# A change to a kernel

A Trainium2 kernel in raw Bass. Each change is traced through the code before it is run; then its result is given, and at the end why.

## The kernel

This version passes the check below. Parts that the changes do not touch are left out, as marked.

~~~python
from collections import deque
from contextlib import ExitStack
import numpy as np
import concourse.bass as bass
from concourse import mybir
ALU = mybir.AluOpType
ACT = mybir.ActivationFunctionType
AX = mybir.AxisListType
F32 = mybir.dt.float32
F16 = mybir.dt.float16
I32 = mybir.dt.int32
U32 = mybir.dt.uint32
NBT = 16
D = 256
EPS = 1e-5
NT0 = 47
NT1 = 127
# ... lines 18 to 23 stand in the diff
          (("k1", 256), ("v1r", 256), ("r1", 256), ("o1", 256), ("fr", 256), ("fk", 1024)),
          (("q2", 512), ("kv2", 1024)),
          (("r0", 16), ("sg", 128), ("su", 128), ("gw", 32)))
WCOLS = {}
WIDTH = []
for _i, _piece in enumerate(PIECES):
    _at = 0
    for _n, _w in _piece:
        WCOLS[_n] = (_i, _at, _w)
        _at += _w
    WIDTH.append(_at)
VEC = ["w1_b", "v1_b", "cw0", "cw1", "cw2", "Dss", "g1", "b1", "td", "tf", "mk", "mv", "mr", "g2", "b2",
       "gx", "bx", "gl", "bl"]
# ... lines 37 to 43 stand in the diff
ROWS = ["w2_b", "bo", "br", "gb"]
class Engine:
    def __init__(self, sem, chained):
        self.q, self.sem, self.n, self.seen, self.chained = [], sem, 0, {}, chained
    def wait(self, *handles):
        for sem, value in handles:
            if self.seen.get(id(sem), 0) < value:
                self.seen[id(sem)] = value
                self.q.append((sem, value))
    def __call__(self, fn, *a, w=(), sig=True, free=False, **kw):
# ... lines 54 to 56 left out
        if sig:
            self.n += 1
            self.q.append((fn, a, kw, self.sem, 1))
        else:
            self.q.append((fn, a, kw, None, 0))
        return (self.sem, self.n)
    def dma(self, fn, out, in_, lane, w=(), **kw):
        self.wait(*w)
        if lane.n:
            self.wait((lane.sem, lane.n))
        lane.n += 16
        self.q.append((fn, (out, in_), kw, lane.sem, 16))
        return (lane.sem, lane.n)
    def gather(self, fn, out, src, idx, lane, w=()):
        self.wait(*w)
        if lane.n:
# ... lines 73 to 78 stand in the diff
        if lane.n:
            self.wait((lane.sem, lane.n))
        lane.n += 16
        def run(eng):
            at = eng.value_load(index, min_val=0, max_val=most)
            eng.dma_start(out, src[bass.ds(at * size, size), :]).then_inc(lane.sem, 16)
        self.q.append((run,))
        return (lane.sem, lane.n)
    def copy_at(self, index, most, size, out, src, w=()):
        self.wait(*w)
        self.n += 1
        def run(eng):
            at = eng.value_load(index, min_val=0, max_val=most)
            eng.tensor_copy(out, src[:, bass.ds(at * size, size)]).then_inc(self.sem, 1)
        self.q.append((run,))
        return (self.sem, self.n)
    def emit(self, eng):
        for item in self.q:
            if len(item) == 1:
                item[0](eng)
            elif len(item) == 2:
                eng.wait_ge(item[0], item[1])
            else:
                fn, a, kw, sem, n = item
# ... lines 103 to 105 left out
class Lane:
    def __init__(self, sem):
        self.sem, self.n = sem, 0
class Slots:
    def __init__(self, items):
        self.q = deque((i, ()) for i in items)
    def get(self):
        return self.q.popleft()
    def put(self, item, *handles):
        self.q.append((item, handles))
def pipeline(items, every=1):
    live, items, n = [], deque(items), 0
    while items or live:
        if items and n % every == 0:
            live.append(items.popleft())
        live = [g for g in live if next(g, "end") != "end"]
        n += 1
def build(nc, ins, out):
    with ExitStack() as ctx:
        nsem = [0]
        def sem():
            nsem[0] += 1
            return ctx.enter_context(nc.semaphore(f"s{nsem[0]}"))
        T = Engine(sem(), False)
        V = Engine(sem(), True)
        A = Engine(sem(), False)
        G = Engine(sem(), True)
        S = Engine(sem(), False)
# ... lines 134 to 137 left out
        def alloc(n):
            at = top[0]
            top[0] += (n + 15) // 16 * 16
            assert top[0] <= limit[0], top[0]
            return arena[:, at:at + n]
        def view(ap, off, dims, p0=0, p1=128):
            base = ap[p0:p1, off:off + 1]
            return bass.AP(tensor=base.tensor, offset=base.offset, ap=[list(base.ap[0])] + [list(d) for d in dims])
        def barrier():
            marks = [(e.sem, e.n) for e in (T, V, A, G)]
            for e in (T, V, A, G, S):
                e.wait(*marks)
        def mm(o, l, r, start, stop, w=(), sig=False):
            return T(t.matmul, o, l, r, start=start, stop=stop, w=w, sig=sig, skip_group_check=True)
        def tr(o, i, idn, w=(), sig=False):
            return T(t.transpose, o, i, idn, w=w, sig=sig)
        def sbc(e, n):
            return e[:, n:n + 1]
        X = alloc(16 * D)
        XT = alloc(2 * 2048)
# ... lines 158 to 172 left out
        def wcol(name, kc, c0=0, n=None):
            i, at, width = WCOLS[name]
# ... lines 175 to 179 left out
        def cc(name, i=0, n=None):
            at, width = CST[name]
            return cst[:, at + i:at + i + (width - i if n is None else n)]
        def row(name, dims, n=0):
            return view(rows, D * ROWS.index(name) + n, dims)
        ident = cc("ident")
        xv = ins["x"].rearrange("(g b t) f -> g t b f", g=4, b=4)
        cv = ins["ctx"].rearrange("(g b t) f -> g t b f", g=4, b=4)
        def load_w(i):
            return S.dma(s.dma_start, view(W[i], 0, [[WIDTH[i], 2], [1, WIDTH[i]]]), ins[f"w{i}"].rearrange("(k p) n -> p k n", p=128), Lane(sem()))
        h_abc = S.dma(s.dma_start, abc[:, 0:96], ins["abc"], Lane(sem()))
        h_vec = S.dma(s.dma_start, vec[:, 0:2 * len(VEC)], ins["vec"], Lane(sem()))
        h_cst = S.dma(s.dma_start, cst, ins["cst"], Lane(sem()))
        h_x, h_w = [], [None] * 5
        for g in range(4):
            h_x.append(S.dma(s.dma_start, view(X, g * 1024, [[256, 4], [1, 256]]), xv[g], Lane(sem())))
            if g == 0:
                h_w[0] = load_w(0)
        h_rows = S.dma(s.dma_start, rows, ins["rows"], Lane(sem()))
        for e in (T, V, A, G):
            e.wait(h_cst)
        ps = Slots(range(8))
        def bank(i):
            return banks[i][:, :]
        def layernorm(src, dst, nb, w=(), act=False):
            st, sw = stats.get()
            V.wait(*w, *sw)
            for b in range(nb):
                V(v.bn_stats, st[:, 6 * b:6 * b + 6], src(b), free=b > 0)
            for b in range(nb):
                V(v.bn_aggr, st[:, 24 + 2 * b:26 + 2 * b], st[:, 6 * b:6 * b + 6], free=b > 0)
            ve = view(st, 25, [[2, nb]])
            h = V(v.tensor_scalar, st[:, 32:32 + nb], ve, EPS, None, ALU.add)
            hp = G(p.tensor_tensor, st[:, 40:40 + nb], st[:, 32:32 + nb], cc("mhalf", 0, nb), ALU.pow, w=[h])
            yield
            V.wait(hp)
            for b in range(nb):
                h = V(v.tensor_scalar, dst(b), src(b), st[:, 24 + 2 * b:25 + 2 * b], st[:, 40 + b:41 + b],
                      ALU.subtract, ALU.mult, free=b > 0)
            stats.put(st, h)
            return h
        def to_feature(src, w, nb=4, nk=2):
            got = []
# ... lines 223 to 239 left out
        kd = nc.dram_tensor("kd", [256, 256], F32, kind="Internal").ap()
# ... lines 241 to 257 left out
        h_kd = S.dma(s.dma_start, kd.rearrange("(m c) j -> c m j", m=2), view(K, 0, [[256, 2], [1, 256]]), Lane(sem()), w=[hk])
# ... lines 259 to 264 left out
        lanes = [Lane(sem()) for _ in range(5)]
        def load_toeplitz(q):
            tb, tw = mP.get()
            src = bass.AP(tensor=kd.tensor, offset=q * 16 * 256, ap=[[1, 128], [256, 16], [1, 128]])
            return tb, S.dma(s.dma_start, view(tb, 0, [[128, 16], [1, 128]]), src, lanes[q % 5], w=[h_kd, *tw])
        toeplitz = deque(load_toeplitz(q) for q in range(5))
        def phase_a(g):
# ... lines 272 to 275 left out
            xs = [XT[:, kc * 2048 + g * 512:kc * 2048 + g * 512 + 512] for kc in range(2)]
# ... lines 277 to 293 left out
            ys = []
            for j in range(3):
                for m, cb, h in cbs:
                    if j == 0:
                        y, yw = cy.get()
# ... lines 299 to 303 left out
            done = []
            for (m, cb, _), (_, y, y4, h) in zip(cbs, ys):
                convbuf.put(cb, h)
                y2, yw = cy.get()
# ... lines 308 to 310 left out
            ys = done
# ... lines 312 to 321 left out
        pipeline([phase_a(g) for g in range(4)])
# ... lines 323 to 349 left out
        pipeline([state_space(q) for q in range(16)])
        for i in (1, 4, 2):
            h_w[i] = load_w(i)
        h_late = [S.dma(s.dma_start, view(wo2, 0, [[256, 4], [1, 256]]), ins["wo2"].rearrange("(k p) n -> p k n", p=128), Lane(sem())),
                  S.dma(s.dma_start, view(wfv, 0, [[256, 8], [1, 256]]), ins["wfv"].rearrange("(k p) n -> p k n", p=128), Lane(sem())),
                  S.dma(s.dma_start, wsd, ins["wsd"], Lane(sem())),
                  S.dma(s.dma_start, b2r[0:16, :], ins["b2"], Lane(sem()))]
# ... lines 357 to 359 left out
        def phase_b(g):
# ... lines 361 to 365 left out
            hb = G(p.tensor_tensor, xg.rearrange("p (b f) -> p b f", b=4), xg.rearrange("p (b f) -> p b f", b=4), row("w2_b", [[0, 4], [1, 256]]), ALU.add, w=[h_rows, h_x[g], h_xt[g]])
            yield
            T.wait(hz)
            for b2 in range(2):
# ... lines 370 to 375 left out
                xx = X[:, g * 1024 + b2 * 512:g * 1024 + b2 * 512 + 512]
# ... lines 377 to 382 left out
        pipeline([phase_b(g) for g in range(4)])
# ... lines 384 to 386 left out
        yg = Slots([held[:, i * 256:(i + 1) * 256] for i in range(8)])
        lg, pr, mi, idf, sm1 = (held[:, at:at + n] for at, n in ((0, 256), (256, 256), (512, 128), (640, 32), (672, 64)))
        OH = held[:, 736:992].bitcast(F16)
        xd0 = nc.dram_tensor("xd0", [2048, 256], F32, kind="Internal").ap()
        h_xd = []
# ... lines 392 to 403 left out
        h_sel = S.dma(s.dma_start, sel, ins["sel"], Lane(sem()))
        clane = [Lane(sem()) for _ in range(2)]
# ... lines 406 to 437 left out
        def pre_c(g):
            c = C[g]
            cb, hc = c["ctx"]
            xg = xrow(g)
            for kc, bk, h in to_feature(lambda b, kc: xg(b)[:, kc * 128:kc * 128 + 128], [h_x1[g]]):
                hx = A(a.activation, XT[:, kc * 2048 + g * 512:kc * 2048 + g * 512 + 512], bank(bk), ACT.Copy, w=[h])
# ... lines 444 to 457 left out
            T.wait(hx, hct, h_w[1])
# ... lines 459 to 579 left out
        def choose_c(g):
            h_xd.append(S.dma(s.dma_start, xd0[512 * g:512 * g + 512, :].rearrange("(c p) f -> p c f", p=128), view(X, g * 1024, [[256, 4], [1, 256]]), Lane(sem()), w=[h_x1[g]]))
# ... lines 582 to 602 left out
            C[g]["oh"] = V(v.tensor_tensor, view(OH, 128 * g, [[16, 8], [1, 16]]), view(idf, 8 * g, [[1, 8], [0, 16]]), view(cc("iota"), 0, [[0, 8], [1, 16]]), ALU.is_equal)
# ... lines 604 to 623 left out
        def nothing():
            yield
        for g in range(2):
            load_c(g)
        for _ in pre_c(0):
            pass
        pre, post, es, slot = None, None, None, [0]
# ... lines 631 to 655 left out
        for _ in post:
            pass
        for _ in post_c(3):
# ... lines 659 to 661 left out
        tri16 = alloc(64).bitcast(F16)
        ones16 = alloc(64).bitcast(F16)
        def route(E, KK, NT, OH, oh_h, keep, spare, big, o):
# ... lines 665 to 672 left out
            V(v.tensor_copy, tri16, cc("tri"))
            V(v.tensor_copy, ones16, cc("ones"), free=True)
            hm = V(v.tensor_copy, view(iok, 0, [[KK, 128], [1, KK]]), view(cc("iota"), 0, [[1, 128], [0, KK]]), free=True)
            b1, w1 = ps.get()
            b2, w2 = ps.get()
            T.wait(hm, oh_h, *w1, *w2)
# ... lines 679 to 685 left out
            V(v.tensor_copy, view(o["cs"], 0, ec), view(bank(b2), 0, [[1, E], [E, 16]]), w=[h2])
            V(v.tensor_copy, view(o["t16"], 0, ec), view(cc("later"), 0, [[0, E], [1, 16]]))
            V(v.tensor_tensor_scan, o["ex"], o["t16"], o["cs"], 0.0, ALU.mult, ALU.add)
            yield
            V(v.tensor_tensor, view(o["t16"], 0, ec), view(o["ex"], 15, [[16, E], [0, 16]]), view(cc("iota128"), 0, [[0, E], [1, 16]]), ALU.is_gt)
            V(v.tensor_tensor, o["ex"], o["ex"], o["cs"], ALU.subtract)
            V(v.tensor_reduce, o["ti"], view(o["t16"], 0, ec), AX.X, ALU.add)
            h1 = V(v.tensor_tensor_scan, o["te"], cc("ones", 0, E), o["ti"], 0.0, ALU.mult, ALU.add)
# ... lines 694 to 696 left out
            V(v.tensor_tensor, o["ti"], o["te"], o["ti"], ALU.subtract)
            ex3 = view(o["ex"], 0, [[1, 16], [16, E]])
            V(v.scalar_tensor_tensor, ex3, view(o["ti"], 0, [[0, 16], [1, E]]), 128.0, ex3, ALU.mult, ALU.add)
            hb = V(v.tensor_tensor, ex3, view(bank(b1), 0, [[E, 16], [1, E]]), ex3, ALU.add, w=[h])
# ... lines 701 to 705 left out
            V(v.tensor_tensor, view(big, 0, [[KK * E, 16], [E, KK], [1, E]]), view(OH, 0, [[KK * E, 16], [E, KK], [1, E]]), view(o["ex"], 0, [[1, 16], [0, KK], [16, E]]), ALU.mult)
# ... lines 707 to 709 left out
            pi, ti, hl = o["posi"].bitcast(I32), o["pos"].bitcast(I32), o["hl"].bitcast(F16)
# ... lines 711 to 716 left out
            o["hexp"] = V(v.tensor_scalar, o["exp"].bitcast(I32), bank(b3)[:, 128:128 + NT], float(E - 1), None, ALU.min, w=[h3])
# ... lines 718 to 750 left out
        for _ in route(16, 2, NT0, OH, h, alloc, alloc, r["big"], r):
# ... lines 752 to 761 left out
        wring = Slots([alloc(ROW0) for _ in range(5)])
        xring = Slots([alloc(256) for _ in range(5)])
        xtr = Slots([alloc(256) for _ in range(2)])
        hr = Slots([XT[:, 2048:3072], XT[:, 3072:4096], alloc(1024)])
        yr = Slots([alloc(256) for _ in range(3)])
        wl = [Lane(sem()) for _ in range(8)]
        xl = [Lane(sem()) for _ in range(8)]
        yl = [Lane(sem()) for _ in range(3)]
        G.wait(r["h"], *h_xd)
        S.wait(r["hexp"])
        exps, gidx = r["exp"].bitcast(I32), r["gidx"].bitcast(I32)
        wbank = ins["bank0"]
        h_ys, first = [], []
        def tile0(i):
            wt, ww = wring.get()
            hw = S.dma_at(exps[0:1, i:i + 1], 15, 128, wt, wbank, wl[i % 5], w=[*ww, *first[i - 1:i]])
            xt_, xw = xring.get()
            hx = G.gather(p.indirect_dma_start, xt_, xd0, gidx[:, i:i + 1], xl[i % 5], w=xw)
# ... lines 780 to 784 left out
            T.wait(hx, *bw)
# ... lines 786 to 788 left out
            xt2, xw = xtr.get()
# ... lines 790 to 793 left out
            hb, hbw = hr.get()
            for mg in range(2):
                bk, bw = ps.get()
                T.wait(*bw)
                hs = []
# ... lines 799 to 823 left out
            yb, yw = yr.get()
# ... lines 825 to 830 left out
        pipeline([tile0(i) for i in range(NT0)])
        for e in (T, V, A, G):
            e.wait(*h_ys[-3:])
        G.wait(*h_ys)
        barrier()
        cl = [Lane(sem()) for _ in range(8)]
        posi = posi0.bitcast(I32)
        def comb0(g):
            got = {}
# ... lines 840 to 847 left out
            hx = []
            for b2 in range(2):
# ... lines 850 to 854 left out
                xx = X[:, g * 1024 + b2 * 512:g * 1024 + b2 * 512 + 512]
# ... lines 856 to 858 left out
            for kk in range(2):
                for b in range(4):
                    buf, hb = got[b, kk]
                    xx = X[:, (4 * g + b) * 256:(4 * g + b) * 256 + 256]
# ... lines 863 to 870 left out
        XN = Slots([alloc(2 * 516) for _ in range(2)])
# ... lines 872 to 889 left out
            V(v.tensor_scalar, view(dec, 512 * m + 1, [[128, 4], [1, 127]]), view(cc("ones"), 0, [[0, 4], [1, 127]]), sbc(sm2, 2 + m), None, ALU.mult)
        for _ in range(2):
# ... lines 892 to 894 left out
        def affine(src, hs, gn, bn):
            xn, xw = XN.get()
# ... lines 897 to 900 left out
        def phase_e(g):
            xg = lambda b: X[:, (4 * g + b) * 256:(4 * g + b) * 256 + 256]
            yield from comb0(g)
            xb, xw = xnb.get()
# ... lines 905 to 924 left out
            for m in range(2):
# ... lines 926 to 942 left out
                s1, w1 = sa.get()
                s2, w2 = sbb.get()
# ... lines 945 to 970 left out
            xb, xw = xnb.get()
# ... lines 972 to 996 left out
            for b2 in range(2):
# ... lines 998 to 1002 left out
                t_, tw = th.get()
                h2 = A(a.activation, t_, bank(bk), ACT.Tanh, scale=0.5, w=[h, *tw])
                ps.put(bk, h2)
                ths.append((t_, h2))
# ... lines 1007 to 1009 left out
            for b2 in range(2):
                bk, bw = ps.get()
                T.wait(*bw)
                for b in range(2):
                    for m in range(8):
                        h = mm(bank(bk)[:, b * 256:(b + 1) * 256], kb[:, m * 512 + (2 * b2 + b) * 128:m * 512 + (2 * b2 + b) * 128 + 128], wfv[:, m * 256:m * 256 + 256], m == 0, m == 7, sig=(b == 1 and m == 7))
                t_, h2 = ths[b2]
                h3 = V(v.scalar_tensor_tensor, t_, t_, 1.0, bank(bk), ALU.add, ALU.mult, w=[h, h2])
                ps.put(bk, h3)
                xx = X[:, g * 1024 + b2 * 512:g * 1024 + b2 * 512 + 512]
                h3 = V(v.scalar_tensor_tensor, xx, t_, 0.5, xx, ALU.mult, ALU.add, w=[hxx])
                th.put(t_, h3)
            kk_.put(kb, h)
            yield
            yield from layernorm(xg, xg, 4)
            yield
        pipeline([phase_e(g) for g in range(4)], every=2)
# ... lines 1027 to 1042 stand in the diff
        LT = Slots([alloc(2048) for _ in range(2)])
        qT = Slots([alloc(2048) for _ in range(2)])
        kl = Slots([alloc(2048) for _ in range(2)])
        kx = Slots([alloc(512) for _ in range(3)])
        V2 = Slots([alloc(2 * 520) for _ in range(3)])
        rp = Slots([alloc(1024) for _ in range(2)])
        sb = Slots([alloc(512) for _ in range(5)])
        pt = Slots([alloc(512) for _ in range(3)])
# ... lines 1051 to 1053 left out
        clane2 = [Lane(sem())]
        for _ in range(3):
            b, _w = V2.get()
            h = G(p.memset, view(b, 64, [[65, 16], [1, 1]]), 1.0)
            V2.put(b, h)
        F = [dict() for _ in range(4)]
        FB = [dict() for _ in range(16)]
        def pre_f(g):
            c = F[g]
            xg = xrow(g)
            cb, cw = ctxb.get()
            hc = S.dma(s.dma_start, view(cb, 0, [[256, 4], [1, 256]]), cv[g], clane2[0], w=cw)
            xb, xw = xnb.get()
# ... lines 1067 to 1075 left out
            cg = lambda b: cb[:, b * 256:(b + 1) * 256]
# ... lines 1077 to 1101 left out
        def keys_f(g, b):
# ... lines 1103 to 1109 left out
            V(v.tensor_tensor, view(rb, 0, [[64, 8], [1, 64]]), view(bank(bk), 0, [[64, 8], [1, 64]]), view(cc("cos"), 0, [[0, 8], [1, 64]]), ALU.mult, w=[h, *rw], free=True)
            h = V(v.tensor_tensor, view(rb, 512, [[64, 8], [32, 2], [1, 32]]), view(bank(bk), 32, [[64, 8], [-32, 2], [1, 32]]), view(cc("sin"), 0, [[0, 8], [32, 2], [1, 32]]), ALU.mult, free=True)
            ps.put(bk, h)
            hr = G(p.tensor_tensor, rb[:, 0:512], rb[:, 0:512], rb[:, 512:1024], ALU.add, w=[h])
# ... lines 1114 to 1116 left out
            for src in range(2):
                bk, bw = ps.get()
                T.wait(*bw)
                at = 1024 - 1024 * src
# ... lines 1121 to 1130 left out
            T.wait(hr, *bw)
# ... lines 1132 to 1137 left out
        def block_f(g, b, r_):
# ... lines 1139 to 1165 left out
            for j in range(2):
                hd = 2 * (2 * (r_ % 2) + j) + r_ // 2
                o_ = bank(pb[hd // 4][0])[:, (hd % 4) * 65:(hd % 4) * 65 + 65]
                for sc in range(2):
                    h = mm(o_, b2[:, j * 256 + sc * 128:j * 256 + sc * 128 + 128], vb[:, 520 * sc + hd * 65:520 * sc + hd * 65 + 65], sc == 0, sc == 1, sig=(j == 1 and sc == 1))
            pt.put(b2, h)
            if r_ == 3:
                V2.put(vb, h)
                o, ow = oc2.get()
                V.wait(h, *ow)
                for i in range(2):
                    V(v.reciprocal, m_[:, 16 + 4 * i:20 + 4 * i], view(bank(pb[i][0]), 64, [[65, 4]]))
                    ho = V(v.tensor_tensor, view(o, 256 * i, [[64, 4], [1, 64]]), view(bank(pb[i][0]), 0, [[65, 4], [1, 64]]), view(m_, 16 + 4 * i, [[1, 4], [0, 64]]), ALU.mult)
                    ps.put(pb[i][0], ho)
                sm.put(m_, ho)
                c["o"], c["ho"] = o, ho
# ... lines 1182 to 1239 stand in the diff
            o = c["o"]
            bk, bw = ps.get()
            T.wait(c["ho"], *bw)
            for m in range(4):
                h = tr(bank(bk)[:, m * 128:(m + 1) * 128], o[:, m * 128:(m + 1) * 128], ident, sig=(m == 3))
            oc2.put(o, h)
            ot, tw = oT2.get()
            hot = A(a.activation, ot, bank(bk), ACT.Copy, w=[h, *tw])
# ... lines 1248 to 1251 left out
            for m in range(4):
                h = mm(bank(bk)[:, 0:256], ot[:, m * 128:(m + 1) * 128], wo2[:, m * 256:(m + 1) * 256], m == 0, m == 3, sig=(m == 3))
# ... lines 1254 to 1257 left out
            h = yield from layernorm(lambda _b: xg, lambda _b: xg, 1)
            yield
            if b == 3:
                yield from choose_f(g, h)
                yield
        items = [pre_f(0)] + [nothing() for _ in range(7)] + [keys_f(0, 0)] + [nothing() for _ in range(4)]
        last = None
        for g in range(4):
            for b in range(4):
# ... lines 1267 to 1270 left out
                    n = 4 * g + b + 1
                    blocks.insert(0, keys_f(n // 4, n % 4))
                if b == 0 and g < 3:
                    blocks.insert(2, pre_f(g + 1))
                items += blocks
                last = (g, b)
        pipeline(items + [nothing() for _ in range(3)] + [post_f(*last)])
# ... lines 1278 to 1338 stand in the diff
            yield
            bk, bw = ps.get()
            T.wait(h, hw, *bw)
            for u in range(2):
                for j in range(2):
                    h = mm(bank(bk)[0:I, u * 128:(u + 1) * 128], wt[:, (2 * u + j) * I:(2 * u + j) * I + I], xt2[:, j * 128:(j + 1) * 128], j == 0, j == 1, sig=(u == 1 and j == 1))
            xtr.put(xt2, h)
            hb, hbw = hr.get()
            h = A(a.activation, hb[0:I, 0:128], bank(bk)[0:I, 0:128], ACT.Silu, w=[h, *hbw])
            yield
            h = V(v.tensor_tensor, hb[0:I, 0:128], bank(bk)[0:I, 128:256], hb[0:I, 0:128], ALU.mult, w=[h], free=True)
            ps.put(bk, h)
            yield
            bk, bw = ps.get()
            h = mm(bank(bk)[:, 0:256], hb[0:I, 0:128], wt[0:I, 4 * I:4 * I + 256], True, True, w=[h, *bw], sig=True)
            if I == 128:
                wring.put(wt, h)
            else:
# ... lines 1357 to 1367 stand in the diff
            for name in ("sg", "su"):
                bk, bw = ps.get()
                T.wait(*bw)
                for kc in range(2):
                    h = mm(bank(bk), wcol(name, kc), XT[:, kc * 2048 + g * 512:kc * 2048 + g * 512 + 512], kc == 0, kc == 1, sig=(kc == 1))
                bks.append(bk)
            s_, sw = sh.get()
            h = A(a.activation, s_, bank(bks[0]), ACT.Silu, w=[h, *sw])
            hs = V(v.tensor_tensor, s_, bank(bks[1]), s_, ALU.mult, w=[h], free=True)
            ps.put(bks[0], hs)
            ps.put(bks[1], hs)
            yield
            for b in range(4):
                c = 4 * g + b
                bk, bw = ps.get()
                h = mm(bank(bk)[:, 0:256], s_[:, b * 128:b * 128 + 128], wsd, True, True, w=[hs, *bw, *h_late], sig=True)
# ... lines 1384 to 1445 stand in the diff
            yield
        pipeline([comb1(c) for c in range(16)])
        S.wait(*h_out)
        block = ctx.enter_context(nc.Block())
        @block.sync
        def _(e):
            S.emit(e)
# ... lines 1453 to 1462 left out
        def _(e):
            G.emit(e)
def constants():
    c = np.zeros((128, NC), np.float32)
    def put(name, val):
        at, w = CST[name]
        c[:, at:at + w] = val
    r = np.arange(128)
    put("ident", np.eye(128))
    put("tri", r[:, None] < r[None, :])
    put("ones", 1.0)
    put("iota", r[None, :])
    put("iota128", 128.0 * np.arange(16)[None, :])
    put("tok", r[:, None] + 128.0 * np.arange(16)[None, :])
    put("part", r[:, None])
    even = (r // 16) % 2 == 0
    put("mask", np.stack([even, ~even], 1) / 16.0)
    put("mhalf", -0.5)
    put("less", (np.arange(4)[None, :] < np.arange(4)[:, None]).reshape(1, 16))
    put("later", (np.arange(16) > 0)[None, :])
# ... lines 1483 to 1488 stand in the diff
    r = np.arange(128)
    lines = (r[:, None] % 32 == np.arange(4)[None, :])[:, :, None].repeat(128, 2).reshape(128, 512)
    halves = np.broadcast_to(np.arange(32)[None, :] < 16, (128, 32))
    return np.concatenate([lines, halves, ~halves], 1).astype(np.float32)
def kernel(**inputs):
    import concourse.bacc as bacc
    from concourse.bass_utils import run_bass_kernel_spmd as run
    I = {k: np.asarray(x) for k, x in inputs.items()}
    cat = lambda xs: np.ascontiguousarray(np.concatenate(xs, 1))
    pieces = [
        [I["L0_attn_w1_w"].T, I["L0_attn_v1_w"].T, I["L0_attn_w2_w"].T],
        [I["L0_xattn_Wq"].T, I["L0_xattn_Wk"].T, I["L0_xattn_Wv"].T, I["L0_xattn_Wo"].T],
        [I["L1_attn_Wk"], I["L1_attn_Wv"], I["L1_attn_Wr"], I["L1_attn_Wo"], I["L1_attn_Wfr"], I["L1_attn_Wfk"]],
        [I["L1_xattn_Wq"], I["L1_xattn_Wkv"]],
        [I["L0_ffn_Wr"], I["L1_ffn_shared_w_gate"], I["L1_ffn_shared_w_up"], I["L1_ffn_gate_weight"].T]]
    col = lambda x: x.reshape(2, 128).T
    cw = I["L0_attn_conv_w"]
    vec = cat([col(x) for x in (
        I["L0_attn_w1_b"], I["L0_attn_v1_b"], cw[:, 0, 0], cw[:, 0, 1], cw[:, 0, 2], I["L0_attn_D_ssm"],
        I["L1_attn_ln1_g"], I["L1_attn_ln1_b"], I["L1_attn_time_decay"], I["L1_attn_time_first"],
        I["L1_attn_mix_k"], I["L1_attn_mix_v"], I["L1_attn_mix_r"], I["L1_attn_ln2_g"], I["L1_attn_ln2_b"],
# ... lines 1510 to 1531 left out
~~~

## The check

Each version is built for the chip and then run in the instruction-level simulator with its race detector on. The run must end, and the outputs must be finite and agree with the reference within bounds. A version can fail by a data race, a semaphore race, a deadlock, NaN or inf, wrong values, a read of memory that it has not written, or a refusal by the build. The simulator fills memory that was never written with NaN and refuses most reads of bytes that still belong to an earlier tile. The race detector takes semaphore waits and drains, with what follows from them, as order. Queue order serves between TensorE's matmuls and transposes, except in the row-tile case below; on another engine it does not order a compute instruction's write after an earlier compute instruction's read, whatever the distance. It also counts as data races, when nothing orders them, two engines on one PSUM bank and 32-partition quadrant, reads included; two matmuls from different row tiles of one tiling mode into one bank and quadrant; and two Pool instructions in which different Q7 cores both read or both write the same 16 partitions, the cores being counted from each operand's start partition. A wait on an engine's compute instruction covers its earlier compute instructions. Most reads of SBUF or PSUM bytes last written under another tensor's name are refused, padding included.

## Change 1, to the kernel above

~~~diff
--- before.py
+++ after.py
@@ -18,6 +18,7 @@
 NTA = 31
 ROW0 = 2048 + 2048 + 8
 ROW1 = 256 + 256 + 256
+ROWX = 258
 ROWA = 128 + 128 + 256
 PIECES = ((("w1", 256), ("v1", 256), ("w2", 256)),
           (("q0", 256), ("k0", 256), ("v0", 256), ("o0", 256)),
@@ -37,7 +38,7 @@
 CST = {}
 _at = 0
 for _n, _w in (("ident", 128), ("tri", 128), ("ones", 128), ("iota", 128), ("iota128", 16), ("tok", 16),
-               ("part", 1), ("mask", 2), ("mhalf", 16), ("less", 16), ("later", 16), ("cos", 64), ("sin", 64)):
+               ("part", 1), ("mask", 2), ("mhalf", 16), ("less", 16), ("later", 16), ("cos", 64), ("sin", 64), ("slot", 7)):
     CST[_n] = (_at, _w)
     _at += _w
 NC = _at
@@ -73,6 +74,23 @@
             self.wait((lane.sem, lane.n))
         lane.n += 16
         self.q.append((fn, (out, None, src, bass.IndirectOffsetOnAxis(ap=idx, axis=0)), {}, lane.sem, 16))
+        return (lane.sem, lane.n)
+    def scatter(self, fn, dst, idx, src, lane, w=()):
+        self.wait(*w)
+        if lane.n:
+            self.wait((lane.sem, lane.n))
+        lane.n += 16
+        self.q.append((fn, (dst, bass.IndirectOffsetOnAxis(ap=idx, axis=0), src, None), {}, lane.sem, 16))
+        return (lane.sem, lane.n)
+    def fill_at(self, fn, row, most, n, dst, src, lane, w=()):
+        self.wait(*w)
+        if lane.n:
+            self.wait((lane.sem, lane.n))
+        lane.n += 16
+        def run(eng):
+            at = eng.value_load(row, min_val=0, max_val=most)
+            fn(dst[bass.ds(at, n), :], src).then_inc(lane.sem, 16)
+        self.q.append((run,))
         return (lane.sem, lane.n)
     def dma_at(self, index, most, size, out, src, lane, w=()):
         self.wait(*w)
@@ -1027,16 +1045,36 @@
         barrier()
         limit[0] = 53200
         top[0], limit[0] = 45776, 53200
-        xd1 = nc.dram_tensor("xd1", [2048, 256], F32, kind="Internal").ap()
-        h_xd1 = []
-        score = alloc(1536)
-        sc_, sb_, gs8 = score[:, 0:512], score[:, 512:1024], score[:, 1024:1536]
-        gs, cmp_, cmp2, gmask = alloc(64), alloc(256), alloc(256), alloc(64)
-        mx1, mi1, id6 = alloc(128), alloc(128), alloc(96)
-        OH6h = alloc(1536).bitcast(F16)
-        big6 = alloc(3072)
-        tw6, twn, ida = alloc(96), alloc(32), alloc(16)
-        OHA = alloc(128).bitcast(F16)
+        xs1 = nc.dram_tensor("xs1", [(32 * 17 + 1) * 128, ROWX], F32, kind="Internal").ap()
+        xsa = nc.dram_tensor("xsa", [(16 * 17 + 1) * 128, ROWX], F32, kind="Internal").ap()
+        ys1 = nc.dram_tensor("ys1", [1 + 7 * 2048, 256], F32, kind="Internal").ap()
+        XB = Slots([alloc(7 * ROWX) for _ in range(2)])
+        sc_, sb_, gs8 = alloc(128), alloc(128), alloc(128)
+        gs, cmp_, cmp2, gmask = alloc(16), alloc(64), alloc(64), alloc(16)
+        mx1, mi1, id6 = alloc(32), alloc(32), alloc(24)
+        OH6h = alloc(384).bitcast(F16)
+        OHA = alloc(32).bitcast(F16)
+        big6 = alloc(768)
+        tw6, twn, ida = alloc(24), alloc(32), alloc(4)
+        tri16, ones16 = alloc(64).bitcast(F16), alloc(64).bitcast(F16)
+        run = alloc(48)
+        run1, runa = run[:, 0:32], run[:, 32:48]
+        zi, none = alloc(48), alloc(ROWX)
+        at1, ata = alloc(128), alloc(64)
+        pk = alloc(28)
+        pki = alloc(4 * 28)
+        V(v.tensor_copy, tri16, cc("tri"))
+        V(v.tensor_copy, ones16, cc("ones"), free=True)
+        V(v.tensor_scalar, run1, cc("iota", 0, 32), 2176.0, None, ALU.mult, free=True)
+        h = V(v.tensor_scalar, runa, cc("iota", 0, 16), 2176.0, None, ALU.mult, free=True)
+        for b in [XB.get()[0] for _ in range(2)]:
+            h = V(v.memset, view(b, 6 * ROWX + 256, [[1, 1]]), 0.1, free=True)
+            XB.put(b, h)
+        sl = [Lane(sem()) for _ in range(7)]
+        h_s1, h_sa = [], []
+        h_none = V(v.memset, none, 0.0, free=True)
+        h_s1.append(S.dma(s.dma_start, xs1[32 * 2176:32 * 2176 + 128, :], none[:, 0:ROWX], Lane(sem()), w=[h_none]))
+        h_sa.append(S.dma(s.dma_start, xsa[16 * 2176:16 * 2176 + 128, :], none[:, 0:ROWX], Lane(sem())))
         top[0], limit[0] = marks[3], 45776
         ctxb = Slots([alloc(1024)])
         xnb = Slots([alloc(1024)])
@@ -1182,58 +1220,94 @@
             yield
         FR = {}
         def choose_f(g, hx):
-            h_xd1.append(S.dma(s.dma_start, xd1[512 * g:512 * g + 512, :].rearrange("(c p) f -> p c f", p=128), view(X, g * 1024, [[256, 4], [1, 256]]), Lane(sem()), w=[hx]))
+            if g:
+                A.wait(FR[g - 1])
             bk, h = yield from logits(g, "gw", 32, hx)
-            s_, sb1 = sc_[:, 128 * g:128 * g + 128], sb_[:, 128 * g:128 * g + 128]
-            h = A(a.activation, s_, bank(bk)[:, 0:128], ACT.Exp, scale=-1.0, w=[h])
+            h = A(a.activation, sc_, bank(bk)[:, 0:128], ACT.Exp, scale=-1.0, w=[h])
             ps.put(bk, h)
             yield
-            V(v.tensor_scalar, s_, s_, 1.0, None, ALU.add, w=[h])
-            V(v.reciprocal, s_, s_)
-            V(v.tensor_tensor, view(sb1, 0, [[32, 4], [1, 32]]), view(s_, 0, [[32, 4], [1, 32]]), row("gb", [[0, 4], [1, 32]]), ALU.add)
+            V(v.tensor_scalar, sc_, sc_, 1.0, None, ALU.add, w=[h])
+            V(v.reciprocal, sc_, sc_)
+            V(v.tensor_tensor, view(sb_, 0, [[32, 4], [1, 32]]), view(sc_, 0, [[32, 4], [1, 32]]), row("gb", [[0, 4], [1, 32]]), ALU.add)
             yield
             for i in range(16):
-                V(v.max, gs8[:, 128 * g + 8 * i:128 * g + 8 * i + 8], sb1[:, 8 * i:8 * i + 8], free=i > 0)
-            gsg, gm = gs[:, 16 * g:16 * g + 16], gmask[:, 16 * g:16 * g + 16]
-            V(v.tensor_tensor, gsg, view(gs8, 128 * g, [[8, 16]]), view(gs8, 128 * g + 1, [[8, 16]]), ALU.add)
-            yield
-            cg, dg = cmp_[:, 64 * g:64 * g + 64], cmp2[:, 64 * g:64 * g + 64]
-            c3, d3 = view(cg, 0, [[16, 4], [4, 4], [1, 4]]), view(dg, 0, [[16, 4], [4, 4], [1, 4]])
-            gi, gj = view(gsg, 0, [[4, 4], [1, 4], [0, 4]]), view(gsg, 0, [[4, 4], [0, 4], [1, 4]])
+                V(v.max, gs8[:, 8 * i:8 * i + 8], sb_[:, 8 * i:8 * i + 8], free=i > 0)
+            V(v.tensor_tensor, gs, view(gs8, 0, [[8, 16]]), view(gs8, 1, [[8, 16]]), ALU.add)
+            yield
+            c3, d3 = view(cmp_, 0, [[16, 4], [4, 4], [1, 4]]), view(cmp2, 0, [[16, 4], [4, 4], [1, 4]])
+            gi, gj = view(gs, 0, [[4, 4], [1, 4], [0, 4]]), view(gs, 0, [[4, 4], [0, 4], [1, 4]])
             V(v.tensor_tensor, c3, gj, gi, ALU.is_equal)
             V(v.tensor_tensor, d3, gj, gi, ALU.is_gt, free=True)
             V(v.tensor_tensor, c3, c3, view(cc("less"), 0, [[0, 4], [4, 4], [1, 4]]), ALU.mult)
             V(v.tensor_tensor, c3, c3, d3, ALU.add)
-            V(v.tensor_reduce, gm, view(cg, 0, [[4, 16], [1, 4]]), AX.X, ALU.add)
-            yield
-            V(v.tensor_scalar, gm, gm, 2.0, None, ALU.is_lt)
-            V(v.tensor_scalar, dg[:, 0:16], gm, 1.0, 3e38, ALU.subtract, ALU.mult)
-            s8 = view(sb1, 0, [[8, 16], [1, 8]])
-            V(v.tensor_tensor, s8, s8, view(gm, 0, [[1, 16], [0, 8]]), ALU.mult)
-            V(v.tensor_tensor, s8, s8, view(dg, 0, [[1, 16], [0, 8]]), ALU.add)
-            yield
-            for c in range(4 * g, 4 * g + 4):
-                V(v.max, mx1[:, 8 * c:8 * c + 8], sb_[:, 32 * c:32 * c + 32], free=c > 4 * g)
-            for c in range(4 * g, 4 * g + 4):
-                V(v.max_index, mi1.bitcast(U32)[:, 8 * c:8 * c + 8], mx1[:, 8 * c:8 * c + 8], sb_[:, 32 * c:32 * c + 32], free=c > 4 * g)
-            V(v.tensor_copy, view(id6, 24 * g, [[6, 4], [1, 6]]), view(mi1.bitcast(U32), 32 * g, [[8, 4], [1, 6]]))
-            yield
-            V(v.tensor_tensor, view(OH6h, 768 * g, [[32, 24], [1, 32]]), view(id6, 24 * g, [[1, 24], [0, 32]]), view(cc("iota"), 0, [[0, 24], [1, 32]]), ALU.is_equal)
-            V(v.tensor_tensor, view(big6, 768 * g, [[192, 4], [32, 6], [1, 32]]), view(OH6h, 768 * g, [[192, 4], [32, 6], [1, 32]]), view(s_, 0, [[32, 4], [0, 6], [1, 32]]), ALU.mult)
-            yield
-            tg = tw6[:, 24 * g:24 * g + 24]
-            t3, w1, w2 = view(tg, 0, [[6, 4], [1, 6]]), twn[:, 4 * g:4 * g + 4], twn[:, 16 + 4 * g:20 + 4 * g]
-            V(v.tensor_reduce, tg, view(big6, 768 * g, [[32, 24], [1, 32]]), AX.X, ALU.add)
+            V(v.tensor_reduce, gmask, view(cmp_, 0, [[4, 16], [1, 4]]), AX.X, ALU.add)
+            yield
+            V(v.tensor_scalar, gmask, gmask, 2.0, None, ALU.is_lt)
+            V(v.tensor_scalar, cmp2[:, 0:16], gmask, 1.0, 3e38, ALU.subtract, ALU.mult)
+            s8 = view(sb_, 0, [[8, 16], [1, 8]])
+            V(v.tensor_tensor, s8, s8, view(gmask, 0, [[1, 16], [0, 8]]), ALU.mult)
+            V(v.tensor_tensor, s8, s8, view(cmp2, 0, [[1, 16], [0, 8]]), ALU.add)
+            yield
+            for c in range(4):
+                V(v.max, mx1[:, 8 * c:8 * c + 8], sb_[:, 32 * c:32 * c + 32], free=c > 0)
+            for c in range(4):
+                V(v.max_index, mi1.bitcast(U32)[:, 8 * c:8 * c + 8], mx1[:, 8 * c:8 * c + 8], sb_[:, 32 * c:32 * c + 32], free=c > 0)
+            V(v.tensor_copy, view(id6, 0, [[6, 4], [1, 6]]), view(mi1.bitcast(U32), 0, [[8, 4], [1, 6]]))
+            if g:
+                V.wait(F[g - 1]["ranked"])
+            oh = V(v.tensor_tensor, view(OH6h, 0, [[32, 24], [1, 32]]), view(id6, 0, [[1, 24], [0, 32]]), view(cc("iota"), 0, [[0, 24], [1, 32]]), ALU.is_equal)
+            mg = mi1.bitcast(I32)
+            V(v.tensor_scalar, mg, mg, 1, None, ALU.logical_shift_right)
+            V(v.tensor_copy, ida, view(mg, 0, [[8, 4]]))
+            oh = V(v.tensor_tensor, view(OHA, 0, [[16, 4], [1, 16]]), view(ida, 0, [[1, 4], [0, 16]]), view(cc("iota"), 0, [[0, 4], [1, 16]]), ALU.is_equal)
+            yield
+            bk, bw = ps.get()
+            T.wait(oh, *bw)
+            for at, lhs in ((0, tri16), (192, ones16)):
+                for kk in range(6):
+                    mm(bank(bk)[:, at:at + 128], lhs, view(OH6h, kk * 32, [[192, 4], [1, 32]]), kk == 0, kk == 5)
+                h = mm(bank(bk)[:, at + 128:at + 192], lhs, OHA, True, True, sig=(at > 0))
+            F[g]["ranked"] = h
+            V(v.tensor_tensor, view(big6, 0, [[192, 4], [32, 6], [1, 32]]), view(OH6h, 0, [[192, 4], [32, 6], [1, 32]]), view(sc_, 0, [[32, 4], [0, 6], [1, 32]]), ALU.mult)
+            t3, w1, w2 = view(tw6, 0, [[6, 4], [1, 6]]), twn[:, 0:4], twn[:, 16:20]
+            FR[g] = V(v.tensor_reduce, tw6, view(big6, 0, [[32, 24], [1, 32]]), AX.X, ALU.add)
             V(v.tensor_reduce, w1, t3, AX.X, ALU.add)
             V(v.tensor_scalar, w1, w1, 1e-20, None, ALU.add)
             V(v.reciprocal, w2, w1)
             V(v.tensor_tensor, t3, t3, view(w2, 0, [[1, 4], [0, 6]]), ALU.mult)
-            V(v.tensor_scalar, tg, tg, 0.2, None, ALU.mult)
-            yield
-            mg = mi1.bitcast(I32)[:, 32 * g:32 * g + 32]
-            V(v.tensor_scalar, mg, mg, 1, None, ALU.logical_shift_right)
-            V(v.tensor_copy, ida[:, 4 * g:4 * g + 4], view(mg, 0, [[8, 4]]))
-            FR[g] = V(v.tensor_tensor, view(OHA, 64 * g, [[16, 4], [1, 16]]), view(ida, 4 * g, [[1, 4], [0, 16]]), view(cc("iota"), 0, [[0, 4], [1, 16]]), ALU.is_equal)
+            V(v.tensor_scalar, tw6, tw6, 0.2, None, ALU.mult)
+            yield
+            V.wait(h)
+            for c in range(4):
+                V(v.tensor_tensor, at1[:, 32 * c:32 * c + 32], bank(bk)[:, 32 * c:32 * c + 32], run1, ALU.add)
+                V(v.tensor_tensor, ata[:, 16 * c:16 * c + 16], bank(bk)[:, 128 + 16 * c:144 + 16 * c], runa, ALU.add, free=True)
+                V(v.tensor_tensor, run1, bank(bk)[:, 192 + 32 * c:224 + 32 * c], run1, ALU.add)
+                h = V(v.tensor_tensor, runa, bank(bk)[:, 320 + 16 * c:336 + 16 * c], runa, ALU.add, free=True)
+            ps.put(bk, h)
+            if g == 3:
+                F[g]["counted"] = V(v.tensor_copy, zi.bitcast(I32), run)
+            V(v.tensor_tensor, view(big6, 0, [[192, 4], [32, 6], [1, 32]]), view(OH6h, 0, [[192, 4], [32, 6], [1, 32]]), view(at1, 0, [[32, 4], [0, 6], [1, 32]]), ALU.mult)
+            V(v.tensor_tensor, ata, OHA, ata, ALU.mult, free=True)
+            V(v.tensor_reduce, pk[:, 0:24], view(big6, 0, [[32, 24], [1, 32]]), AX.X, ALU.add)
+            V(v.tensor_reduce, pk[:, 24:28], view(ata, 0, [[16, 4], [1, 16]]), AX.X, ALU.add, free=True)
+            at = pki.bitcast(I32)[:, 28 * g:28 * g + 28]
+            hp = V(v.tensor_copy, at, pk)
+            yield
+            for c in range(4):
+                b, w = XB.get()
+                xx = X[:, (4 * g + c) * 256:(4 * g + c + 1) * 256]
+                hc = A(a.activation, view(b, 0, [[ROWX, 7], [1, 256]]), view(xx, 0, [[0, 7], [1, 256]]), ACT.Copy, w=[hx, *w])
+                F[g]["copied"] = hc
+                V(v.tensor_copy, view(b, 256, [[ROWX, 6]]), tw6[:, 6 * c:6 * c + 6], w=w)
+                hd = V(v.tensor_scalar, view(b.bitcast(I32), 257, [[ROWX, 7]]), cc("slot"), 896.0 * (4 * g + c), None, ALU.add, free=True)
+                hs = []
+                for kk in (6, 0, 1, 2, 3, 4, 5):
+                    i = 24 + c if kk == 6 else 6 * c + kk
+                    h = G.scatter(p.indirect_dma_start, xsa if kk == 6 else xs1, at[:, i:i + 1], b[:, ROWX * kk:ROWX * kk + ROWX], sl[kk], w=[hc, hd, hp])
+                    (h_sa if kk == 6 else h_s1).append(h)
+                    hs.append(h)
+                XB.put(b, *hs)
+                yield
         def post_f(g, b):
             c = FB[4 * g + b]
             xg = xrow(g)(b)
@@ -1278,61 +1352,86 @@
         barrier()
         limit[0] = 45776
         top[0] = marks[4]
-        h_xd, h6 = h_xd1, FR[3]
         WB = alloc(32 * ROW1)
-        tri16, ones16 = alloc(64).bitcast(F16), alloc(64).bitcast(F16)
-        ys1 = nc.dram_tensor("ys1", [NT1 * 128, 256], F32, kind="Internal").ap()
-        ysa = nc.dram_tensor("ysa", [NTA * 128, 256], F32, kind="Internal").ap()
         h_wb = []
         def load_experts():
             i = len(h_wb)
             h_wb.append(S.dma(s.dma_start, view(WB, 4 * i * ROW1, [[ROW1, 4], [1, ROW1]]), ins["bank1"][512 * i:512 * (i + 1), :].rearrange("(e p) n -> p e n", p=128), Lane(sem())))
         for i in range(4):
             load_experts()
-        r1, ra, spare_at = {}, {}, [0]
-        def spare(n):
-            at = spare_at[0]
-            spare_at[0] += (n + 15) // 16 * 16
-            assert spare_at[0] <= 3072
-            return big6[:, at:at + n]
-        for _ in route(16, 1, NTA, OHA, h6, alloc, spare, alloc(256), ra):
-            pass
-        G.wait(ra["h"], *h_xd)
-        S.wait(ra["hexp"])
         old = arena[:, wo2_at:wo2_at + 3072]
-        aring = Slots([old[:, i * ROWA:(i + 1) * ROWA] for i in range(4)] + [alloc(ROWA) for _ in range(2)])
-        yr = Slots([old[:, 2048 + i * 256:2304 + i * 256] for i in range(4)])
-        xring = Slots([score[:, i * 256:(i + 1) * 256] for i in range(6)])
-        xtr = Slots([alloc(256) for _ in range(3)])
-        hr = Slots([alloc(128) for _ in range(3)])
+        aring = Slots([old[:, i * ROWA:(i + 1) * ROWA] for i in range(6)])
+        yr = Slots([alloc(256) for _ in range(4)])
+        xring = Slots([alloc(ROWX) for _ in range(6)])
+        wring = Slots([alloc(ROW1) for _ in range(3)])
+        xtr = Slots([big6[:, i * 256:(i + 1) * 256] for i in range(3)])
+        hr = Slots([sc_, sb_])
         sh = Slots([alloc(512)])
-        wring = Slots([big6[:, i * ROW1:(i + 1) * ROW1] for i in range(4)])
-        h_ya, h_y1 = [], []
-        yl += [Lane(sem())]
-        def tile1(i, n, I, r, ys, done):
-            exps, gidx = r["exp"].bitcast(I32), r["gidx"].bitcast(I32)
+        twd = alloc(2 * (NTA + NT1))
+        zeros = zi.bitcast(I32)
+        zl = [Lane(sem()) for _ in range(8)]
+        S.wait(F[3]["counted"])
+        A.wait(F[3]["counted"])
+        for e in range(16):
+            h_sa.append(S.fill_at(s.dma_start, zeros[0:1, 32 + e:33 + e], 16 * 2176 - 128, 128, xsa, none[:, 0:ROWX], zl[e % 4]))
+        for e in range(32):
+            h_s1.append(A.fill_at(a.dma_start, zeros[0:1, e:e + 1], 32 * 2176 - 128, 128, xs1, none[:, 0:ROWX], zl[4 + e % 4]))
+        def tables(E, NT, run, o):
+            cnt, t16, ti, te = alloc(E), sh1[:, 0:16 * E], alloc(E), alloc(E)
+            o["exp"], o["blk"] = alloc(NT), alloc(NT)
+            V(v.scalar_tensor_tensor, cnt, cc("iota", 0, E), -2176.0, run, ALU.mult, ALU.add)
+            V(v.tensor_tensor, view(t16, 0, [[16, E], [1, 16]]), view(cnt, 0, [[1, E], [0, 16]]), view(cc("iota128"), 0, [[0, E], [1, 16]]), ALU.is_gt)
+            V(v.tensor_reduce, ti, view(t16, 0, [[16, E], [1, 16]]), AX.X, ALU.add)
+            h = V(v.tensor_tensor_scan, te, cc("ones", 0, E), ti, 0.0, ALU.mult, ALU.add)
+            yield
+            bk, bw = ps.get()
+            T.wait(h, *bw)
+            tr(bank(bk)[0:E, 0:128], te, ident)
+            h = tr(bank(bk)[0:E, 128:256], ti, ident, sig=True)
+            tT, cmp_ = sh2[0:E, 0:256], sh2[0:E, 256:256 + NT]
+            h = V(v.tensor_copy, tT, bank(bk)[0:E, 0:256], w=[h])
+            ps.put(bk, h)
+            h = V(v.tensor_scalar, cmp_, cc("iota", 0, NT)[0:E, :], tT[:, 0:1], None, ALU.is_ge)
+            yield
+            bk, bw = ps.get()
+            T.wait(h, *bw)
+            mm(bank(bk)[:, 0:NT], cc("ones")[0:E, :], cmp_, True, True)
+            h = mm(bank(bk)[:, 128:128 + NT], tT[:, 128:256], cmp_, True, True, sig=True)
+            j = sh3[:, 0:NT]
+            V(v.tensor_tensor, j, cc("iota", 0, NT), bank(bk)[:, 128:128 + NT], ALU.subtract, w=[h])
+            V(v.tensor_scalar, o["exp"].bitcast(I32), bank(bk)[:, 0:NT], float(E - 1), None, ALU.min, free=True)
+            h = V(v.scalar_tensor_tensor, j, bank(bk)[:, 0:NT], 17.0, j, ALU.mult, ALU.add)
+            ps.put(bk, h)
+            o["h"] = V(v.tensor_scalar, o["blk"].bitcast(I32), j, 17.0 * E, None, ALU.min)
+            yield
+        sh1, sh2, sh3 = (WB[:, 24576 - 512 * (i + 1):24576 - 512 * i] for i in range(3))
+        r1, ra = {}, {}
+        h_y = []
+        xl1, yl1 = [Lane(sem()) for _ in range(6)], [Lane(sem()) for _ in range(4)]
+        def tile1(i, n, I, r, xs):
+            exps, blks = r["exp"].bitcast(I32), r["blk"].bitcast(I32)
             xt_, xw = xring.get()
-            hx = G.gather(p.indirect_dma_start, xt_, xd1, gidx[:, i:i + 1], xl[n % 6], w=xw)
-            yield
+            hx = S.dma_at(blks[0:1, i:i + 1], 17 * (16 if I == 64 else 32), 128, xt_[:, 0:ROWX], xs, xl1[n % 6], w=[r["h"], *xw])
             if I == 64 and i % 4 == 3 and len(h_wb) < 8:
                 load_experts()
+            yield
             if I == 64:
                 wt, ww = aring.get()
                 hw = S.dma_at(exps[0:1, i:i + 1], 15, 128, wt[:, 0:ROWA], ins["banka"], wl[n % 6], w=ww)
             yield
-            yield
             bk, bw = ps.get()
             T.wait(hx, *bw)
             for j in range(2):
                 h = tr(bank(bk)[:, j * 128:(j + 1) * 128], xt_[:, j * 128:(j + 1) * 128], ident, sig=(j == 1))
-            xring.put(xt_, h)
+            tw = twd[:, 2 * n:2 * n + 2]
+            hd = V(v.tensor_copy, tw, xt_[:, 256:258], w=[hx], free=True)
+            xring.put(xt_, h, hd)
             xt2, xw = xtr.get()
             if I == 128:
                 h = A(a.activation, xt2, bank(bk)[:, 0:256], ACT.Copy, w=[h, *xw])
             else:
                 h = V(v.tensor_copy, xt2, bank(bk)[:, 0:256], w=[h, *xw], free=True)
             ps.put(bk, h)
-            yield
             if I == 128:
                 wt, ww = wring.get()
                 hw = V.copy_at(exps[0:1, i:i + 1], 31, ROW1, wt, WB, w=[*ww, *h_wb])
@@ -1357,11 +1456,11 @@
                 aring.put(wt, h)
             hr.put(hb, h)
             yb, yw = yr.get()
-            h = A(a.activation, yb, bank(bk)[:, 0:256], ACT.Copy, w=[h, *yw])
+            h = A(a.activation, yb, bank(bk)[:, 0:256], ACT.Copy, scale=tw[:, 0:1], w=[h, hd, *yw])
             ps.put(bk, h)
-            h = S.dma(s.dma_start, ys[i * 128:(i + 1) * 128, :], yb, yl[n % 4], w=[h])
+            h = G.scatter(p.indirect_dma_start, ys1, tw.bitcast(I32)[:, 1:2], yb, yl1[n % 4], w=[h, hd])
             yr.put(yb, h)
-            done.append(h)
+            h_y.append(h)
             yield
         def shared(g, last):
             bks = []
@@ -1384,62 +1483,47 @@
                 if b == 3:
                     sh.put(s_, h)
                 xx = X[:, c * 256:(c + 1) * 256]
-                h = V(v.tensor_tensor, xx, bank(bk)[:, 0:256], xx, ALU.add, w=[h, *h_xd], free=True)
+                h = V(v.tensor_tensor, xx, bank(bk)[:, 0:256], xx, ALU.add, w=[h, F[g]["copied"]], free=True)
                 ps.put(bk, h)
                 last[c] = h
                 yield
         h_sh = {}
-        items = [route(32, 6, NT1, OH6h, h6, alloc, alloc, big6, r1)]
-        for i in range(NTA):
-            items.append(tile1(i, i, 64, ra, ysa, h_ya))
-            if i % 7 == 3 and i < 28:
-                items.append(shared(i // 7, h_sh))
-        pipeline(items)
+        for _ in tables(16, NTA, runa, ra):
+            pass
+        S.wait(*h_sa)
+        def all_shared():
+            for g in range(4):
+                yield from shared(g, h_sh)
+        items = [all_shared(), tables(32, NT1, run1, r1)] + [nothing() for _ in range(8)]
+        pipeline(items + [tile1(i, i, 64, ra, xsa) for i in range(NTA)])
         assert len(h_sh) == 16 and len(h_wb) == 8
-        G.wait(*h_ya, r1["h"])
-        V.wait(r1["h"], r1["hexp"])
-        posa = ra["posi"].bitcast(I32)
-        ag = Slots([r1["ex"][:, 0:256], r1["cs"][:, 0:256]])
-        agl = [Lane(sem()) for _ in range(2)]
-        def anchor(c):
-            b, w = ag.get()
-            hb = G.gather(p.indirect_dma_start, b, ysa, posa[:, c:c + 1], agl[c % 2], w=w)
-            yield
-            yield
-            yield
-            yield
-            xx = X[:, c * 256:(c + 1) * 256]
-            h = V(v.scalar_tensor_tensor, xx, b, 0.1, xx, ALU.mult, ALU.add, w=[hb, h_sh[c]], free=True)
-            ag.put(b, h)
-            yield
-        items = []
-        for i in range(NT1):
-            items.append(tile1(i, NTA + i, 128, r1, ys1, h_y1))
-            if i % 7 == 3 and i // 7 < 16:
-                items.append(anchor(i // 7))
-        pipeline(items)
-        G.wait(*h_y1)
-        yg = Slots([big6[:, i * 256:(i + 1) * 256] for i in range(12)])
-        cl = [Lane(sem()) for _ in range(12)]
+        S.wait(*h_s1)
+        V.wait(r1["h"])
+        pipeline([tile1(i, NTA + i, 128, r1, xs1) for i in range(NT1)])
+        S.wait(*h_y)
+        S.wait((V.sem, V.n))
+        yg = Slots([WB[:, i * 1792:(i + 1) * 1792] for i in range(6)])
         acc = Slots([xtr.get()[0] for i in range(3)])
+        cl = [Lane(sem()) for _ in range(6)]
         ol = [Lane(sem()) for _ in range(3)]
-        pos1 = r1["posi"].bitcast(I32)
-        cnt = [0]
+        red = Slots([WB[:, 6 * 1792 + i * 256:6 * 1792 + (i + 1) * 256] for i in range(2)])
         h_out = []
         def comb1(c):
-            got = []
-            for kk in range(6):
-                b, w = yg.get()
-                got.append((b, G.gather(p.indirect_dma_start, b, ys1, pos1[:, 6 * c + kk:6 * c + kk + 1], cl[cnt[0] % 12], w=w)))
-                cnt[0] += 1
+            b, w = yg.get()
+            hb = S.dma(s.dma_start, b, ys1[1 + 896 * c:1 + 896 * (c + 1), :].rearrange("(p k) f -> p (k f)", k=7), cl[c % 6], w=w)
+            yield
+            yield
+            yield
             yield
             xx = X[:, c * 256:(c + 1) * 256]
-            for kk, (b, hb) in enumerate(got):
-                h = V(v.scalar_tensor_tensor, xx, b, sbc(tw6, 6 * c + kk), xx, ALU.mult, ALU.add, w=[hb])
-                yg.put(b, h)
+            t_, tw = red.get()
+            h = V(v.tensor_reduce, t_, view(b, 0, [[1, 256], [256, 7]]), AX.X, ALU.add, w=[hb, *tw], free=True)
+            yg.put(b, h)
+            h = V(v.tensor_tensor, xx, t_, xx, ALU.add, w=[h, h_sh[c]], free=True)
+            red.put(t_, h)
             yield
             ac, aw = acc.get()
-            h = yield from layernorm(lambda b: xx, lambda b: ac, 1, w=aw)
+            h = yield from layernorm(lambda b: xx, lambda b: ac, 1, w=[h, *aw])
             h = S.dma(s.dma_start, out[c * 128:(c + 1) * 128, :], ac, ol[c % 3], w=[h])
             acc.put(ac, h)
             h_out.append(h)
@@ -1483,6 +1567,7 @@
     inv = (1.0 / np.float32(10000.0) ** (np.arange(0, 64, 2, dtype=np.float32) / np.float32(64))).astype(np.float32)
     th = (r.astype(np.float32)[:, None] * inv[None, :]).astype(np.float32)
     put("cos", np.concatenate([np.cos(th), np.cos(th)], 1))
+    put("slot", 1 + 7 * r[:, None] + np.arange(7)[None, :])
     put("sin", np.concatenate([-np.sin(th), np.sin(th)], 1))
     return c
 def selectors():
~~~

### Trace

1. Hunks in order.
 - `ROWX = 258`. CST gains `slot` (7 columns).
 - `scatter` and `fill_at` are new DMA helpers on lanes.
 - Setup at 45776: DRAM `xs1`, `xsa`, `ys1`; slots `XB`; per-group buffers from `sc_` to `pk` reused over g; `pki` with 28 columns for each group; running counts `run1`, `runa`; a zero row `none`.
 - `choose_f` ranks tokens itself and scatters rows to expert regions.
 - After the barrier: fills, `tables`, a block-load `tile1`, and a scatter to `ys1`.
 - `shared` waits on `copied`; `anchor` is gone; `comb1` reads seven rows per token.
 - `constants` fills `slot`.

2. Constants and space. The old CST width is 512+32+1+2+48+128 = 723, the new one 730; an allocation by `alloc` rounds both to 736. The setup arena holds 3616 (XB) + 384 + 160 + 96 + 384 + 32 + 768 + 80 + 128 + 48 + 48 + 272 + 192 + 32 + 112 = 6352 columns. The limit is 7424, so 1072 columns (4288 bytes) remain. The later arena, after `marks[4]`, cannot be totalled because that mark is left out.

3. Do shared buffers in `choose_f` get overwritten early? `sc_` is written by ScalarE after `A.wait(FR[g - 1])`; that reduce follows the chained multiply that last reads `sc_`. `OH6h` and `OHA` are read by TensorE, and `V.wait(F[g - 1]["ranked"])` stands before their next write. The remaining per-group buffers up to `pk` stay on VectorE, whose non-free instructions wait on the preceding one; `pki` has its own columns for each group, and an `XB` slot is taken again only behind its scatters. For `free` pairs: the write of `runa` follows `run1`, which is chained behind the `ata` read of `runa`. Closed.

4. Ranking in PSUM. The first half writes columns 0..127 with six accumulations and then 128..191; the second writes 192..319 and 320..383. Each accumulation group finishes before the next start. The Trainium skill's PSUM page says a start clears bits and not data, so finished sums survive. The adds for c=3 read 288..319 and 368..383, in range, after `V.wait(h)`.

5. Row numbers. Expert e starts at 2176e, and 2048 tokens at most leave 128 rows for the fill: 31*2176+2048 = 32*2176-128, exactly the bound. Scatter c=0, kk=6 takes index column 24 and kk=5 takes 5; c=3, kk=5 takes 23. `at` sits at 28g in `pki`, up to 112. The order reaches GpSimd through `w=[hc, hd, hp]`. The weight copy precedes `hd` on VectorE and is covered. The weight 0.1 in column 6*258+256 is set once, and ScalarE writes only 256 columns per slot, so it remains.

6. Is a block read before its tail is written? A block needs rows up to the next multiple of 128; the fill writes rows count..count+127. Blank tiles clamp to block 17E, which is the `none` block. `S.wait(*h_sa)` and `S.wait(*h_s1)` precede the respective loads and include scatters, fills and the blank block. No unwritten row is loaded.

7. `tables`, E=16 and 32. `t16` uses 256 or 512 columns of `sh1`; `sh2` needs 256+127 = 383. For a tile past the end the expert sum is E, the product 17E, and the clamp holds. The three scratch areas lie in WB columns 23040..24575, which is inside expert chunk 7. Chunk 7 is loaded at i=15. Does it overtake the scratch readers? Tile 15's S queue first waits for the xring slot returned by tile 9, including `hd` on VectorE. Tile 0 enters at tick 10, so `tables(32)` was queued on VectorE well before, and VectorE there waited for the matmuls. Closed.

8. Slots. `hr` has two: get at tick t+1, put at t+3, older generators first, so two are held at most. `wring` holds t, t+1, t+2, then puts before the next get: three suffice. `aring` needs four of six. `xring` needs two of six and `xtr` one of three. No build-time empty queue.

9. The slot number travels as fp32 bits through `tensor_copy` into `tw`: an fp32-to-fp32 copy of a small integer's bits, a subnormal. The Trainium skill does not say that VectorE flushes it here, and the DMAs move bytes. Every real token slot 1+896c+7p+k is written once, k=6 by the anchor tile, so `comb1` reads only written rows after `S.wait(*h_y)`. Tile totals 96+31 = 127 and 16+15 = 31 cover the worst case.

10. Does anything order the writes of `ys1` row 0? Padding rows carry slot 0 and value 0 (scale 0), and tiles n and n+1 use different lanes of `yl1`, so their scatters can be in flight together and both write row 0. Nothing in the lines orders them. Row 0 is never read (`ys1[1 + 896 * c...`), and every writer puts zero there, so no value suffers. The Trainium skill's DMA page says that of duplicate indices in one DMA one writer's data lands. Whether the detector follows data-dependent scatter rows is not decided by the printed lines; this stays the open exposure.

11. `comb1`. `S.wait((V.sem, V.n))` stands before WB is reused, covering the `copy_at` readers; `red` is written after `hb`, hence after that wait. The last reader of the `xtr` slots used as `acc` is TensorE, and VectorE's later multiply waits for it through the Silu. Closed.

12. Weighing. Indices, space in the first arena, slots and waits all close. The riskiest new access is the scatter to `ys1`: its useful rows are disjoint, and `S.wait(*h_y)` closes their reads, but the dump row is written without order. A pass is forecast narrowly, with a DRAM data race on that row the likeliest failure.

Verdict before the run: it passes the check (chance of passing: 60 in 100).

### Result

The version failed with a data race.

~~~text
RaceCondition: Single-core race (core 0)
WRITE(ys1) without proper synchronization with prior op WRITE(ys1) that updates s91 to 32, but this WRITE only waited on s91 >= 16. Both are SDMA packets (numbered per (queue, engine) ring, over the whole run, in the order their producers registered them): prior is packets on SWDGE queue 0 (qPoolDynamic) engines 0,1,2,3,4,5,6,7,8,9,10,11,12,13,14,15 (#195 on engine 0); current is packets on SWDGE queue 0 (qPoolDynamic) engines 0,1,2,3,4,5,6,7,8,9,10,11,12,13,14,15 (#196 on engine 0): the two DMAs spray these bytes over their engines differently (or the simulator does not know which engine move [cut]
Prior Instruction I-24088 :  PL DMACopy out=[dt.float32@ys1_set:[[256, 14337], [1, 256]]] in=[dt.float32@arena_set+39152:[[53200, 128], [1, 256]], dt.int32@arena_set+44633:[[53200, 128], [1, 1]], R[Pool_last_index_24086]] queue=qPoolDynamic mode=Copy oob_is_err=True cce_op=AluOpType.bypass single_packet=False ant_dge_precooked=False  update:S[s91]+=16
Current Instruction I-24094 :  PL DMACopy out=[dt.float32@ys1_set:[[256, 14337], [1, 256]]] in=[dt.float32@arena_set+39408:[[53200, 128], [1, 256]], dt.int32@arena_set+44635:[[53200, 128], [1, 1]], R[Pool_last_index_24092]] queue=qPoolDynamic mode=Copy oob_is_err=True cce_op=AluOpType.bypass single_packet=False ant_dge_precooked=False  update:S[s92]+=16
~~~

## Trying a fix

Step 10 names this fault. The `tw` columns 44633 and 44635 and `yb` columns 39152 and 39408 fit tiles 4 and 5: tile 4 is the second user of `yl1[0]`, so it raises s91 to 32, while tile 5 on s92 knows only 16. The writes need disjoint padding rows on different lanes.

~~~diff
--- before.py
+++ after.py
@@ -1048,5 +1048,5 @@
         xs1 = nc.dram_tensor("xs1", [(32 * 17 + 1) * 128, ROWX], F32, kind="Internal").ap()
         xsa = nc.dram_tensor("xsa", [(16 * 17 + 1) * 128, ROWX], F32, kind="Internal").ap()
-        ys1 = nc.dram_tensor("ys1", [1 + 7 * 2048, 256], F32, kind="Internal").ap()
+        ys1 = nc.dram_tensor("ys1", [4 + 7 * 2048, 256], F32, kind="Internal").ap()
         XB = Slots([alloc(7 * ROWX) for _ in range(2)])
         sc_, sb_, gs8 = alloc(128), alloc(128), alloc(128)
@@ -1425,5 +1425,6 @@
                 h = tr(bank(bk)[:, j * 128:(j + 1) * 128], xt_[:, j * 128:(j + 1) * 128], ident, sig=(j == 1))
             tw = twd[:, 2 * n:2 * n + 2]
-            hd = V(v.tensor_copy, tw, xt_[:, 256:258], w=[hx], free=True)
+            V(v.tensor_copy, tw[:, 0:1], xt_[:, 256:257], w=[hx], free=True)
+            hd = V(v.tensor_scalar, tw.bitcast(I32)[:, 1:2], xt_.bitcast(I32)[:, 257:258], float(n % 4), None, ALU.max, free=True)
             xring.put(xt_, h, hd)
             xt2, xw = xtr.get()
@@ -1511,5 +1512,5 @@
         def comb1(c):
             b, w = yg.get()
-            hb = S.dma(s.dma_start, b, ys1[1 + 896 * c:1 + 896 * (c + 1), :].rearrange("(p k) f -> p (k f)", k=7), cl[c % 6], w=w)
+            hb = S.dma(s.dma_start, b, ys1[4 + 896 * c:4 + 896 * (c + 1), :].rearrange("(p k) f -> p (k f)", k=7), cl[c % 6], w=w)
             yield
             yield
@@ -1568,5 +1569,5 @@
     th = (r.astype(np.float32)[:, None] * inv[None, :]).astype(np.float32)
     put("cos", np.concatenate([np.cos(th), np.cos(th)], 1))
-    put("slot", 1 + 7 * r[:, None] + np.arange(7)[None, :])
+    put("slot", 4 + 7 * r[:, None] + np.arange(7)[None, :])
     put("sin", np.concatenate([-np.sin(th), np.sin(th)], 1))
     return c
~~~

Padding of tile n now goes to row n % 4, and tiles sharing that row share a lane, whose wait orders them. Real slots run from 4 to 14339 in 14340 rows, so `max` leaves them alone, and the integers are exact in fp32. `hd` is the later VectorE write and covers the weight copy. No arena space is added. Repeated rows inside one scatter remain, and later phases that the first run never reached could still fail. Chance of passing: 72 in 100.

The patched version passed the check.

The pass confirms that separating the dump rows by lane ends the race. The patch cures the fault for the check: tiles on different lanes no longer share a row, and it adds no wait. It gives up the single dump row and adds one VectorE instruction per tile. Rows repeated within one scatter remain and passed here; the patched version was not run on a chip.

## Why change 1 failed

The rule comes from the race detector: unordered writes of two DMAs to the same bytes race, whatever their data and even if nobody reads them. The Trainium skill's DMA page likewise gives the completion semaphore as the order between DMAs. Before the change, tile i stored its block at `ys[i * 128:(i + 1) * 128, :]`, so padding rows had rows of their own and different lanes needed no order. By the code `comb1` starts at row 1 and the padding values are zero, so this order changes no output.

On a chip. Only the checker objects to this; by the code and the pages no harm to the result on a chip follows (not run).

The trace in hindsight. Step 10 found the exact pair: "tiles n and n+1 use different lanes of `yl1`, so their scatters can be in flight together and both write row 0". It then left the fault as an open exposure, because no value suffers and because it was unsettled whether the detector follows scatter rows. Harmless values do not answer the check's own rule. Step 12 consequently put a pass at 60 in 100 above a race that had been derived, although it named a race on that row "the likeliest failure". Its "slots and waits all close" did not fit step 10, which had found no wait between those scatters.

Doubt about row tracking helped a pass only if such scatters were not checked at all. If rows are followed, padding in neighbouring tiles meets at the dump row. If the whole tensor counts, neighbouring scatters, which use different lanes, meet with nothing to order them. The patched version keeps four lanes, only separates their dump rows, and passes, which shows that rows are followed.

Step 10 also cited the DMA page on duplicate indices but did not weigh its demand that indices be unique within one DMA. A tile with two or more padding rows still breaks that in the patched version. The check let it pass, and since the repeated writes carry zeros to an unread row, the result does not depend on which one lands. Recounted, 6352 columns, 1072 spare, and the tile totals 127 and 31 hold.

To carry over. When a scatter parks padding rows in a dump row, check that two DMAs in flight on different lanes cannot name the same row. Equal or unread data does not order the writes for the race detector.
